# A change to a kernel

A Trainium2 kernel in raw Bass. Each change is traced through the code before it is run; then its result is given, and at the end why.

## The inputs

From the reference program:

~~~python
kernel_name = 'mk_macaron_d1_jaxref_r8_848dd0'
~~~

The reference program's inputs, by name, type and shape:

~~~text
L0_attn_x: float32 [8, 256, 128]
L0_attn_Wq: float32 [128, 128]
L0_attn_bq: float32 [128]
L0_attn_Wk: float32 [128, 32]
L0_attn_bk: float32 [32]
L0_attn_Wv: float32 [128, 32]
L0_attn_bv: float32 [32]
L0_attn_Wo: float32 [128, 128]
L0_attn_bo: float32 [128]
L0_ffn_Wqkv: float32 [6, 128, 3072]
L0_ffn_q_scale: float32 [6, 64]
L0_ffn_k_scale: float32 [6, 64]
L0_ffn_Wo: float32 [6, 1024, 128]
L0_ffn_ln_g: float32 [6, 128]
L0_ffn_ln_b: float32 [6, 128]
L0_ffn_W1: float32 [6, 128, 682]
L0_ffn_b1: float32 [6, 682]
L0_ffn_W2: float32 [6, 341, 128]
L0_ffn_b2: float32 [6, 128]
~~~

## The kernel

This version passes the check below. Parts that the changes do not touch are left out, as marked.

~~~python
from contextlib import ExitStack
import numpy as np
import concourse.bass as bass
from concourse import mybir
F32 = mybir.dt.float32
F32R = mybir.dt.float32r
BF16 = mybir.dt.bfloat16
ALU = mybir.AluOpType
ACT = mybir.ActivationFunctionType
AX_X = mybir.AxisListType.X
P = 128
DIM = 128
DEPTH = 6
HEADS = 16
DIM_HEAD = 64
HALF = DIM_HEAD // 2
WINDOW = 32
# ... lines 18 to 20 left out
M_HEADS = 16
M_GROUPS = 4
M_DIM = DIM // M_HEADS
M_REP = M_HEADS // M_GROUPS
B = 8
T = 256
TOKENS = B * T
TILES = T // P
GH = 4
PAIRS = GH * DIM_HEAD // P
GCOLS = GH * DIM_HEAD
# ... lines 32 to 34 left out
KEYS = 2 * WINDOW
BAND = P + WINDOW
KPAD = T + WINDOW
CHUNK = 512
CHUNKS = TOKENS // CHUNK
FFN_ROWS = [128, 128, DIM_INNER - 256]
FFN_BLOCKS = len(FFN_ROWS)
MASKED = -1.0e30
LN_EPS = 1e-5
INV_NORM_MAX = 1e12
SQ_SCALE = 2.0**16
ACT_SET = "natural_log_exp_and_others"
GELU_SET = "gelu_and_others"
# ... lines 48 to 53 stand in the diff
    inv_freq = f(1.0) / np.power(f(10000.0), half / f(DIM_HEAD))
    t = np.arange(T, dtype=f)
    angle = (t[:, None] * inv_freq[None, :]).astype(f)
    base = ((half + f(0.4 * DIM_HEAD)) / f(1.4 * DIM_HEAD)).astype(f)
    power = ((t - f(T // 2)) / f(WINDOW // 2)).astype(f)
    scale = np.power(base[None, :], power[:, None]).astype(f)
    cos, sin = np.cos(angle), np.sin(angle)
    for_qk = (scale * f(QK_SCALE), f(1.0) / scale)
    own = np.stack([np.concatenate([cos * s, cos * s], 1) for s in for_qk], 1)
    partner = np.stack([np.concatenate([-sin * s, sin * s], 1) for s in for_qk], 1)
    rows = np.stack([own, partner], 1).reshape(TILES, P, 2, 2, DIM_HEAD).transpose(1, 2, 0, 3, 4)
    return np.ascontiguousarray(rows.astype(f))
def window_mask():
    a = np.arange(P)[:, None, None] % WINDOW
    window = np.arange(2)[None, :, None] * (P // WINDOW) + np.arange(P)[:, None, None] // WINDOW
    k = np.arange(KEYS)[None, None, :]
    seen = (k >= a) & (k <= a + WINDOW) & ((window > 0) | (k >= WINDOW))
    return np.where(seen, 0.0, MASKED).astype(np.float32)
def middle_rotary():
    f = np.float32
    freq = np.exp(-(np.arange(0, M_DIM, 2, dtype=f) / f(M_DIM)) * np.log(f(10000.0))).astype(f)
    angle = (np.arange(T, dtype=f)[:, None] * freq).astype(f)
    d = np.arange(P) % M_DIM
    cos, sin = np.cos(angle)[:, d // 2].T, np.sin(angle)[:, d // 2].T
# ... lines 78 to 84 stand in the diff
        "centre": (np.eye(P) - 1.0 / P).astype(f),
        "average": np.full((P, P), 1.0 / P, f),
        "rotary": rotary_constants().reshape(P, -1),
# ... lines 88 to 93 stand in the diff
    out = io["out"]
    values = constants()
    const_dram = {n: nc.inline_tensor(v, name="const_" + n).ap() for n, v in values.items()}
    with ExitStack() as ctx:
        def sb(name, shape, dt=F32):
            return ctx.enter_context(nc.sbuf_tensor(name, shape, dt))
        def sem(name):
            return ctx.enter_context(nc.semaphore(name))
        ps_pair = [ctx.enter_context(nc.psum_tensor(f"ps_pair{i}", [P, 2, 512], F32)) for i in range(4)]
        bank = [ps_pair[i // 2][:, i % 2, :] for i in range(8)]
        m_out = bank[0].rearrange("p (a n) -> p a n", a=2)[:, :, 0:M_HEADS * (M_DIM + 1)].rearrange("p a (h d) -> p a h d", d=M_DIM + 1)
        cst = {n: sb("c_" + n, list(v.shape)) for n, v in values.items()}
        ident = cst["identity"]
        rot = cst["rotary"][:, :].rearrange("p (r a n) -> p r a n", r=2, a=TILES)
        ident_bf = sb("ident_bf", [P, P], BF16)
        mask_bf = sb("mask_bf", [P, 2, KEYS], BF16)
        causal_bf = sb("causal_bf", [P, P], BF16)
# ... lines 111 to 132 left out
        rotated = sb("rotated", [P, TILES * 2 * GCOLS])
        qk_norm = sb("qk_norm", [P, TILES * 2 * GCOLS])
# ... lines 135 to 154 left out
        m_w = sb("m_w", [P, 4, P])
        m_wk = sb("m_wk", [P, 2 * M_GROUPS * M_DIM])
        m_wo = sb("m_wo", [P, DIM])
        m_bo = sb("m_bo", [P, 1])
        m_brow = sb("m_brow", [1, 4, P])
        m_bin = sb("m_bin", [1, P + 2 * M_GROUPS * M_DIM])
# ... lines 161 to 174 stand in the diff
            "consts_loaded", "x_loaded", "consts_ready", "m_loaded",
            "w_qkv_loaded", "w_o_loaded", "w_scale_loaded", "w_ln_loaded", "w_1_loaded", "w_2_loaded",
            "x_turned", "x_kept", "out_summed", "out_turned", "out_kept", "out_stored",
            "w_rounded", "w_split", "xs_ready", "xs_split", "tables_ready",
            "qk_ready", "v_ready", "qk_turned", "s_ready", "pt_ready", "pv_ready", "y_ready",
            "squared", "v_saved", "qk_kept", "exped", "lookback_saved", "pt_saved", "sqsum_logged", "rnorm_ready", "out_saved",
            "rotated_parts", "sqsum_ready", "qk_normed", "x_updated", "max_ready", "shifted_scores", "sum_ready", "prec_ready",
# ... lines 182 to 189 stand in the diff
                   for f in ("ln_in", "ln_mid", "ln_out")}
        def final_before(stack):
            return stack + 1
        def each_unit(engine, stack, unit):
            U0, G0 = stack * UNITS, stack * DEPTH
            for u in range(3):
                unit(U0 + u, u, G0, u)
            with engine.Fori(3, B) as u:
                unit(U0 + u, u, G0, 3)
            with engine.Fori(1, DEPTH) as layer:
                for u in range(3):
# ... lines 201 to 206 stand in the diff
            return isinstance(u, int) and u < units
        def ln_tensor(pe, q, src, started):
            def centre(c):
                pe.wait_ge(started[0], started[1] + (c + 1 if started[2] else 0))
                if c >= 2:
                    pe.wait_ge(q["scaled"], c - 1)
                pe.matmul(bank[c % 2], cst["centre"][:, :], src[:, c * CHUNK:(c + 1) * CHUNK],
# ... lines 214 to 221 left out
        def ln_scalar(act, q):
# ... lines 223 to 227 left out
            def rstd(c):
                act.wait_ge(q["var"], c + 1)
                if c >= 2:
                    act.wait_ge(q["scaled"], c - 1)
                act.activation(ln_rstd[:, c % 2, :], bank[2], ACT.Ln, bias=eps_col[:, 0:1]).then_inc(q["logged"], 1)
                act.wait_ge(q["logged"], c + 1)
                act.activation(ln_rstd[:, c % 2, :], ln_rstd[:, c % 2, :], ACT.Exp, scale=-0.5).then_inc(q["rstd"], 1)
            return square, rstd
        def ln_vector(dve, q, dst):
            for c in range(CHUNKS):
                dve.wait_ge(q["rstd"], c + 1)
                nc.vector.tensor_tensor(dst[:, c * CHUNK:(c + 1) * CHUNK], bank[c % 2], ln_rstd[:, c % 2, :], ALU.mult).then_inc(q["scaled"], 1)
# ... lines 240 to 247 left out
        def _(sp):
            for n in values:
                sp.dma_start(cst[n][:, :], const_dram[n]).then_inc(s["consts_loaded"], 16)
            x_in = io["L0_attn_x"].rearrange("b (h p) d -> p (b h) d", p=P)
            sp.dma_start(by_token[:, :].rearrange("p (n d) -> p n d", d=DIM), x_in).then_inc(s["x_loaded"], 16)
            def load_layer(G, final):
# ... lines 254 to 261 left out
                if final is not None:
                    sp.wait_ge(s["y_ready"], 2 * G * B)
# ... lines 264 to 296 left out
        def _(pe):
# ... lines 298 to 302 left out
            def proj_qk(N, g, first):
                if not (first and g == 0):
                    pe.wait_ge(s["rotated_parts"], N)
                for tile in range(TILES):
                    mm = split_product(bank[tile], tile, slice(g * 3 * GCOLS, g * 3 * GCOLS + 2 * GCOLS))
                mm.then_inc(s["qk_ready"], 1)
            def proj_v(N, g, first):
# ... lines 310 to 313 left out
                for tile in range(TILES):
                    mm = split_product(bank[6][:, tile * GCOLS:(tile + 1) * GCOLS], tile,
                                       slice(g * 3 * GCOLS + 2 * GCOLS, (g + 1) * 3 * GCOLS))
                mm.then_inc(s["v_ready"], 1)
            def turn_qk(N, saved):
# ... lines 319 to 321 left out
                for pair in range(PAIRS):
                    for i in range(2):
                        for tile in range(TILES):
                            at = ((tile * 2 + i) * PAIRS + pair) * P
                            mm = pe.transpose(bank[4 + pair][:, (i * TILES + tile) * P:(i * TILES + tile + 1) * P], qk_norm[:, at:at + P], ident[:, :])
                mm.then_inc(s["qk_turned"], 1)
            def scores(N, g, first):
                if not (first and g == 1):
                    pe.wait_ge(s["shifted_scores"], N - 1)
                pe.matmul(bank[3].rearrange("p (f h k) -> p f h k", f=2, h=GH), ident_bf[:, :],
                          mask_bf[:, :, :].unsqueeze(2).broadcast_to((P, 2, GH, KEYS)), start=True, stop=False,
                          skip_group_check=True)
# ... lines 334 to 357 left out
            def attend(N, g, values):
# ... lines 359 to 361 left out
                for pair in range(PAIRS):
                    for hf in range(2):
                        for odd in range(2):
# ... lines 365 to 367 left out
                            if hf == 0:
                                mm = pe.matmul(to[:, 0:BAND], v, bandT[:, h, 0:BAND], start=True, stop=False, skip_group_check=True)
                            else:
                                mm = pe.matmul(to[:, P:T], v, bandT[:, h, BAND:BAND + P], start=False, stop=True, skip_group_check=True)
                mm.then_inc(s["pv_ready"], 1)
            def project_half(half, saved, turned):
# ... lines 374 to 376 left out
                for i in range(n):
                    c = half * n + i
                    mm = pe.matmul(bank[7][:, T:2 * T], wo[:, c, :], outT[:, c, :], start=(i == 0), stop=(i == n - 1))
# ... lines 380 to 388 left out
            def feed_gates(U, u, G, updated, turned):
# ... lines 390 to 394 left out
                for m, rows in enumerate(FFN_ROWS):
                    o = DIM_INNER + m * P
                    mm = pe.matmul(f_at[m][0:rows, :], w1[:, o:o + rows], f_norm[:, :], start=True, stop=True)
                mm.then_inc(s["f_gates"], 1)
            def feed_values(U):
                pe.wait_ge(s["f_gelued"], U - 1)
                for m, rows in enumerate(FFN_ROWS):
                    mm = pe.matmul(f_at[m][0:rows, :], w1[:, m * P:m * P + rows], f_norm[:, :], start=True, stop=True)
                mm.then_inc(s["f_values"], 1)
            def feed_down(U, u, G):
# ... lines 405 to 407 left out
                for m, rows in enumerate(FFN_ROWS):
                    mm = pe.matmul(f_at[0], w2[0:rows, m, :], f_h[0:rows, m, :], start=(m == 0), stop=(m == FFN_BLOCKS - 1))
                mm.then_inc(s["f_y"], 1)
            def stack_body(stack):
                def unit(U, u, G, lag):
                    feed = lag >= 2
                    first = lag == 0
                    for g in range(GROUPS):
                        N = U * GROUPS + g
                        stage = stages(g, lag)
                        if g == 0:
                            pe.wait_ge(s["xs_split"], U + stack + 1)
                        if old_weights(u, 1):
                            pe.wait_ge(s["w_split"], G * GROUPS + g + 1)
                        proj_qk(N, g, first)
                        if g == 3 and feed:
                            feed_gates(U, u, G, 2 * U - 1, N - 3)
                        if g == 2 and feed:
                            feed_variance(U)
                        if stage[1]:
                            turn_qk(N, stage[4])
                        if stage[4]:
                            attend(N, g, N)
                        if g == 0 and lag >= 2:
                            if not old_weights(u, 2):
                                pe.wait_ge(s["w_o_loaded"], (G + 1) * 16)
                            project_half(1, N - 4, N - 3)
                        if g == 1 and lag >= 3:
                            feed_down(U, u, G)
                        if g == 2 and lag >= 1:
                            if not old_weights(u, 1):
                                pe.wait_ge(s["w_o_loaded"], (G + 1) * 16)
                            project_half(0, N - 4, N - 3)
                        if g == 3 and feed:
                            feed_values(U)
                        proj_v(N, g, first)
                        if stage[1]:
                            scores(N, g, first)
                        if stage[3]:
                            read = None
                            if g == 0 and lag >= 2:
                                read = (s["x_updated"], 2 * U - 2)
                            elif g == 2 and lag >= 1:
                                read = (s["x_updated"], 2 * U - 1)
                            elif g == 3 and feed:
                                read = (s["f_mixed"], U - 1)
                            turn_probs(N, g, read)
                        if g == 1 and feed:
                            feed_centre(U, final_before(stack) + U - 2)
# ... lines 457 to 487 left out
            for c in range(CHUNKS):
                for i in range(4):
                    t = c * 4 + i
                    mm = pe.transpose(bank[4 + c][:, i * P:(i + 1) * P], by_token[:, t * P:(t + 1) * P], ident[:, :])
                mm.then_inc(s["x_turned"], 1)
            one_behind(*ln_tensor(pe, ln_sems["ln_in"], baseT, (s["x_kept"], 0, True)))
            pe.wait_ge(s["consts_ready"], 1)
            stack_body(0)
            one_behind(*ln_tensor(pe, ln_sems["ln_mid"], baseT, (s["out_summed"], 0, True)))
            pe.wait_ge(s["m_prepared"], 1)
            for i in range(4):
                mm = pe.matmul(bank[3][:, i:i + 1], m_brow[:, i, :], ones_row[:, 0:1], start=True, stop=True)
# ... lines 500 to 570 stand in the diff
                pe.wait_ge(s["out_summed"], CHUNKS + c + 1)
                for i in range(4):
                    t = c * 4 + i
                    mm = pe.transpose(bank[4 + c][:, i * P:(i + 1) * P], baseT[:, t * P:(t + 1) * P], ident[:, :])
                mm.then_inc(s["out_turned"], 1)
        @block.scalar
        def _(act):
            def copy_shifted(u):
                nc.scalar.copy(xs_hi[0:64, :], xT[0:64, bass.ds(u * T, T)])
                nc.scalar.copy(xs_hi[64:P, 1:T], xT[64:P, bass.ds(u * T, T - 1)]).then_inc(s["xs_ready"], 1)
            def keep_qk(N, g, first):
# ... lines 582 to 587 left out
                nc.scalar.copy(kblock[64:P, :, 1, WINDOW:KPAD], turned[64:P, :, T:2 * T]).then_inc(s["qk_kept"], 1)
            def save_out(N, g, projected):
# ... lines 590 to 593 left out
                nc.scalar.copy(outT[:, 2 * gp:2 * gp + 2, :].rearrange("p a t -> p (a t)"), bank[6]).then_inc(s["out_saved"], 1)
            def save_turned(N, used):
                act.wait_ge(s["pt_ready"], N - 2)
                if used is not None:
                    act.wait_ge(s["pv_ready"], used)
                nc.scalar.copy(bandT[:, :, P:BAND], bank[7][:, 0:P].rearrange("p (h q) -> p h q", h=GH)).then_inc(s["lookback_saved"], 1)
                nc.scalar.copy(bandT[:, :, 0:P], bank[4].rearrange("p (h q) -> p h q", h=GH))
                nc.scalar.copy(bandT[:, :, BAND:BAND + P], bank[5].rearrange("p (h q) -> p h q", h=GH)).then_inc(s["pt_saved"], 1)
            def exponentials(N, g):
                act.wait_ge(s["shifted_scores"], N - 1)
                own = probs[:, g % 2, :, :]
                nc.scalar.activation(own, own, ACT.Exp).then_inc(s["exped"], 1)
            def save_values(N, g):
                act.wait_ge(s["v_ready"], N + 1)
                nc.scalar.copy(vals[:, g, :, :].rearrange("p a n -> p (a n)"), bank[6]).then_inc(s["v_saved"], 1)
            def inverse_norms(N, first):
# ... lines 610 to 612 left out
                nc.scalar.activation(rnorm[:, :], sqsum[:, :], ACT.Ln, scale=SQ_SCALE).then_inc(s["sqsum_logged"], 1)
                act.wait_ge(s["sqsum_logged"], N + 1)
                nc.scalar.activation(rnorm[:, :], rnorm[:, :], ACT.Exp, scale=-0.5,
                                     bias=rnorm_col[:, 0:1]).then_inc(s["rnorm_ready"], 1)
            def round_weights(G, g):
# ... lines 618 to 620 left out
                nc.scalar.copy(w_hi[:, cols], wqkv[:, cols]).then_inc(s["w_rounded"], 1)
# ... lines 622 to 624 left out
            def feed_rstd(U):
                act.wait_ge(s["f_var"], U - 1)
                nc.scalar.activation(f_rstd[:, :], bank[2][:, T:2 * T], ACT.Ln, bias=eps_col[:, 0:1]).then_inc(s["f_logged"], 1)
                act.wait_ge(s["f_logged"], U - 1)
                nc.scalar.activation(f_rstd[:, :], f_rstd[:, :], ACT.Exp, scale=-0.5).then_inc(s["f_rstd_ready"], 1)
# ... lines 630 to 637 left out
            def unit(U, u, G, lag):
                feed = lag >= 2
                first = lag == 0
                new_layer = old_weights(u, 1)
                for g in range(GROUPS):
                    N = U * GROUPS + g
                    stage = stages(g, lag)
                    if new_layer and g == 0:
                        round_weights(G, 0)
                    act.wait_ge(s["qk_ready"], N + 1)
                    if not (first and g == 0):
                        act.wait_ge(s["sqsum_ready"], N)
                    nc.scalar.activation(squares[:, :].rearrange("p (a n) -> p a n", a=TILES), ps_pair[0][:, :, :],
                                         ACT.Square).then_inc(s["squared"], 1)
                    if new_layer and g < GROUPS - 1:
                        round_weights(G, g + 1)
                    if feed and g == 3:
                        feed_gelu(U, u, G)
                    if stage[1]:
                        keep_qk(N, g, first)
                    if stage[4]:
                        save_out(N, g, {0: 2 * U - 3, 2: 2 * U - 2}.get(g) if lag >= 2 else None)
                    if stage[2] and not (feed and g == 3):
                        exponentials(N, g)
                    if feed and g == 2:
                        feed_rstd(U)
                    if g < 3:
                        inverse_norms(N, first and g == 0)
                        if feed and g == 2:
                            nc.scalar.preload_act_table_set(GELU_SET)
                        save_values(N, g)
                    else:
                        if feed:
                            nc.scalar.preload_act_table_set(ACT_SET)
                        act.wait_ge(s["v_ready"], N + 1)
                        copy_shifted((u + 1) % B)
                        inverse_norms(N, False)
                        if feed:
                            exponentials(N, g)
                    if stage[3]:
                        save_turned(N, N - 3 if stage[4] else None)
                    if feed and g == 1:
                        feed_square(U)
            def stack_body(stack):
# ... lines 682 to 700 left out
                save_turned(N + 2, N - 1)
                save_out(N + 3, 3, None)
                feed_square(U + 1)
                feed_rstd(U + 1)
                feed_gelu(U + 1, 1, G)
            act.wait_ge(s["consts_ready"], 1)
            one_behind(*ln_scalar(act, ln_sems["ln_in"]))
# ... lines 708 to 743 stand in the diff
        def _(dve):
            def tables(G0):
                dve.wait_ge(s["w_scale_loaded"], G0 * 16 + 16)
                for n, tab in enumerate((tab_a, tab_b)):
                    last = nc.vector.tensor_tensor(tab[:, :, :], rot[:, n, :, :], qk_rows[:, n:n + 1, :].broadcast_to((P, TILES, 2 * DIM_HEAD)), ALU.mult)
                last.then_inc(s["tables_ready"], 1)
                dve.wait_ge(s["tables_ready"], G0 + 1)
            def split_weights(G):
                cols = slice(0, 3 * GCOLS)
                dve.wait_ge(s["w_rounded"], G * GROUPS + 1)
                nc.vector.tensor_tensor(w_lo[:, cols], wqkv[:, cols], w_hi[:, cols].bitcast(F32), ALU.subtract).then_inc(s["w_split"], 1)
            heads = "p (n h d) -> p n h d"
            def sum_exponentials(N, g, used):
# ... lines 757 to 759 left out
                nc.vector.tensor_reduce(psum_row[:, :], probs[:, g % 2, :, :], AX_X, ALU.add).then_inc(s["sum_ready"], 1)
# ... lines 761 to 764 left out
            def norm_qk(N, turned):
# ... lines 766 to 770 left out
                nc.vector.scalar_tensor_tensor(out=qk_norm[:, :].rearrange(by_head, d=DIM_HEAD),
                                               in0=rnorm[:, :].unsqueeze(2).broadcast_to((P, TILES * 2 * GH, DIM_HEAD)), scalar=INV_NORM_MAX,
                                               in1=rotated[:, :].rearrange(by_head, d=DIM_HEAD),
                                               op0=ALU.min, op1=ALU.mult).then_inc(s["qk_normed"], 1)
            def shift_scores(N, g, placed):
                dve.wait_ge(s["s_ready"], N)
                sc = bank[3].rearrange("p (i k) -> p i k", k=KEYS)
                nc.vector.tensor_reduce(nmax[:, :], sc, AX_X, ALU.max, negate=True).then_inc(s["max_ready"], 1)
# ... lines 779 to 781 left out
                nc.vector.tensor_tensor(probs[:, (g - 1) % 2, :, :], sc, nmax[:, :].unsqueeze(2).broadcast_to((P, 2 * GH, KEYS)),
                                        ALU.add).then_inc(s["shifted_scores"], 1)
            def update_x(count, u):
                dve.wait_ge(s["y_ready"], count)
                at = xT[:, bass.ds(u * T, T)]
                nc.vector.tensor_tensor(at, bank[7][:, T:2 * T], at, ALU.add).then_inc(s["x_updated"], 1)
# ... lines 788 to 790 left out
            def feed_scale(U, u, G):
# ... lines 792 to 794 left out
                nc.vector.scalar_tensor_tensor(out=f_norm[:, :], in0=bank[2][:, 0:T], scalar=ln_cols[:, 0:1], in1=f_rstd[:, :],
                                               op0=ALU.mult, op1=ALU.mult).then_inc(s["f_scaled"], 1)
                dve.wait_ge(s["f_scaled"], U - 1)
                nc.vector.tensor_scalar(f_norm[:, :], f_norm[:, :], ln_cols[:, 1:2], None, ALU.add).then_inc(s["f_normed"], 1)
# ... lines 799 to 814 left out
            def stack_body(stack):
                def unit(U, u, G, lag):
                    feed = lag >= 2
                    first = lag == 0
                    for g in range(GROUPS):
# ... lines 820 to 834 left out
                        for half in range(2):
                            own, partner = (slice(x * HALF, (x + 1) * HALF) for x in (half, 1 - half))
                            part = nc.vector.tensor_tensor(b4[:, :, :, own], qk[:, :, :, partner],
# ... lines 838 to 889 left out
            def add_half(stack):
                dve.wait_ge(s["f_x"], final_before(stack) + (stack + 1) * UNITS)
                for c in range(CHUNKS):
                    at = slice(c * CHUNK, (c + 1) * CHUNK)
                    nc.vector.scalar_tensor_tensor(out=baseT[:, at], in0=xT[:, at], scalar=0.5, in1=baseT[:, at],
                                                   op0=ALU.mult, op1=ALU.add).then_inc(s["out_summed"], 1)
# ... lines 896 to 911 left out
            ln_vector(dve, ln_sems["ln_in"], xT)
            dve.wait_ge(ln_sems["ln_in"]["scaled"], CHUNKS)
# ... lines 914 to 916 left out
            ln_vector(dve, ln_sems["ln_mid"], xT)
            dve.wait_ge(s["m_loaded"], 16 * 8)
            pairs = "p (n two) -> p n two"
            for to, frm in ((m_w[:, 1, :], m_w[:, 0, :]), (m_brow[:, 1, :], m_bin[:, 0:128])):
                t2, f2 = to.rearrange(pairs, two=2), frm.rearrange(pairs, two=2)
# ... lines 922 to 924 left out
            for rows, to, frm in ((P, m_w, m_wk[:, 0:32]), (1, m_brow, m_bin[:, 128:160])):
                for rep in range(M_REP):
                    t3 = to[:, 2, :].rearrange("p (g r d) -> p g r d", r=M_REP, d=M_DIM)[:, :, rep, :]
                    s3 = to[:, 3, :].rearrange("p (g r d) -> p g r d", r=M_REP, d=M_DIM)[:, :, rep, :]
                    f3 = frm.rearrange("p (g d) -> p g d", d=M_DIM)
                    nc.vector.tensor_copy(t3, f3)
# ... lines 931 to 989 stand in the diff
            stack_body(1)
            add_half(1)
            for c in range(CHUNKS):
                dve.wait_ge(s["out_turned"], c + 1)
                nc.vector.tensor_copy(by_token[:, c * CHUNK:(c + 1) * CHUNK], bank[4 + c]).then_inc(s["out_kept"], 1)
        @block.gpsimd
        def _(pool):
            def split_weights(G, g):
                cols = slice(g * 3 * GCOLS, (g + 1) * 3 * GCOLS)
# ... lines 999 to 1005 left out
            def place_probs(N, g, summed, used):
# ... lines 1007 to 1010 left out
                for j in range(P // WINDOW):
                    r = slice(j * WINDOW, (j + 1) * WINDOW)
                    to = nc.gpsimd.tensor_tensor(band[r, g % 2, :, j * WINDOW:j * WINDOW + KEYS], probs[r, g % 2, :, :],
                                                 prec[r, g % 2, :].unsqueeze(2).broadcast_to((WINDOW, 2 * GH, KEYS)), ALU.mult)
                to.then_inc(s["band_ready"], 1)
            def unit(stack, U, u, G, lag):
                new_layer = old_weights(u, 1)
                for g in range(GROUPS):
                    N = U * GROUPS + g
                    stage = stages(g, lag)
                    if stage[3]:
                        pool.wait_ge(s["band_ready"], N - 2)
                    if new_layer and g < GROUPS - 1:
                        split_weights(G, g + 1)
                    pool.wait_ge(s["rotated_parts"], N + 1)
                    if stage[1]:
                        pool.wait_ge(s["qk_normed"], N)
                    nc.gpsimd.tensor_tensor(rotated[:, :], rot_a[:, :], rot_b[:, :], ALU.add).then_inc(s["rotated_ready"], 1)
                    if g == GROUPS - 1:
                        pool.wait_ge(s["rotated_ready"], N + 1)
                        split_shifted(U + stack + 1, (u + 1) % B)
                        pool.wait_ge(s["xs_split"], U + stack + 2)
                    if stage[2]:
                        if new_layer and g < GROUPS - 1:
                            pool.wait_ge(s["w_split"], G * GROUPS + g + 2)
                        place_probs(N, g, N + 1, N - 3 if stage[4] else None)
# ... lines 1037 to 1059 left out
    for part in range(2):
# ... lines 1061 to 1077 left out
~~~

## The check

Each version is built for the chip and then run in the instruction-level simulator with its race detector on. The run must end, and the outputs must be finite and agree with the reference within bounds. A version can fail by a data race, a semaphore race, a deadlock, NaN or inf, wrong values, a read of memory that it has not written, or a refusal by the build. The simulator fills memory that was never written with NaN and refuses most reads of bytes that still belong to an earlier tile. The race detector takes semaphore waits and drains, with what follows from them, as order. Queue order serves between TensorE's matmuls and transposes, except in the row-tile case below; on another engine it does not order a compute instruction's write after an earlier compute instruction's read, whatever the distance. It also counts as data races, when nothing orders them, two engines on one PSUM bank and 32-partition quadrant, reads included; two matmuls from different row tiles of one tiling mode into one bank and quadrant; and two Pool instructions in which different Q7 cores both read or both write the same 16 partitions, the cores being counted from each operand's start partition. A wait on an engine's compute instruction covers its earlier compute instructions. Most reads of SBUF or PSUM bytes last written under another tensor's name are refused, padding included.

## Change 1, to the kernel above

~~~diff
--- before.py
+++ after.py
@@ -48,6 +48,9 @@
 LN2 = 0.6931471805599453
 M_CHUNK_HEADS = 4
 M_CHUNKS = M_HEADS // M_CHUNK_HEADS
+def chunk_heads(c):
+    first = c // 2 * 2
+    return [(first + b, c % 2 * 2 + j) for b in range(2) for j in range(2)]
 def rotary_constants():
     f = np.float32
     half = np.arange(0, DIM_HEAD, 2, dtype=f)
@@ -78,7 +81,8 @@
     return np.ascontiguousarray(np.stack([cos, np.where(d % 2 == 0, -1.0, 1.0)[:, None] * sin], 1).astype(f))
 def constants():
     f = np.float32
-    own_head = (np.arange(P)[:, None] // M_DIM == np.arange(M_HEADS)[None, :]).astype(f)
+    own_head = np.where(np.arange(P)[:, None] // M_DIM % M_REP == np.arange(M_REP)[None, :], M_DIM**-0.5, 0.0).astype(f)
+    own_group = (np.arange(P)[:, None] // (M_REP * M_DIM) == np.arange(M_GROUPS)[None, :]).astype(f)
     causal = np.where(np.arange(P)[None, :] <= np.arange(P)[:, None], 0.0, MASKED).astype(f)
     return {
         "identity": np.eye(P, dtype=f),
@@ -88,6 +92,7 @@
         "mask": window_mask().reshape(P, -1),
         "m_rotary": middle_rotary().reshape(P, -1),
         "own_head": own_head,
+        "own_group": own_group,
         "causal": causal,
     }
 def build_macaron(nc, io):
@@ -161,14 +166,15 @@
         ones_row = sb("ones_row", [1, T])
         m_h = sb("m_h", [P, T])
         m_rot = rot_a[:, :]
-        m_rope = sb("m_rope", [P, 2, T])
-        m_kblock = sb("m_kblock", [P, M_HEADS, T])
-        m_v = sb("m_v", [P, 2, M_GROUPS, M_DIM + 1])
+        m_rope = sb("m_rope", [P, 2, 2, T])
+        m_qblock = sb("m_qblock", [P, 2, M_GROUPS, T])
+        m_kblock = sb("m_kblock", [P, 2, M_REP, T])
+        m_v = sb("m_v", [P, 2, 2, M_GROUPS, M_DIM + 1])
         m_bcol = sb("m_bcol", [P, 4])
-        m_nmax = sb("m_nmax", [P, M_CHUNK_HEADS])
+        m_nmax = sb("m_nmax", [P, 2, M_CHUNK_HEADS])
         m_rec = sb("m_rec", [P, 2 * M_HEADS])
         m_e = [x[:, :].rearrange("p (h t) -> p h t", h=M_CHUNK_HEADS) for x in (rot_b, squares)]
-        m_pT = rotated[:, :].rearrange("p (k h q) -> p k h q", k=2, h=M_CHUNK_HEADS)
+        m_pT = [x[:, :].rearrange("p (k h q) -> p k h q", k=2, h=M_CHUNK_HEADS) for x in (rotated, qk_norm)]
         m_o = sb("m_o", [P, 2, DIM])
         m_oT = sb("m_oT", [P, T])
         s = {n: sem(n) for n in (
@@ -182,8 +188,8 @@
             "rotated_ready", "band_ready",
             "f_copied", "f_centred", "f_squared", "f_var", "f_logged", "f_rstd_ready", "f_scaled", "f_normed",
             "f_gates", "f_gelued", "f_values", "f_mixed", "f_y", "f_x",
-            "m_copied", "m_qk", "m_parts", "m_roped", "m_kblocked", "m_vdone", "m_vsaved",
-            "m_bturned", "m_bsaved", "m_scores", "m_maxed", "m_shifted", "m_exped", "m_recd",
+            "m_copied", "m_k", "m_q", "m_kparts", "m_qparts", "m_kroped", "m_qroped", "m_qblocked", "m_kblocked", "m_vdone", "m_vsaved",
+            "m_bturned", "m_bsaved", "m_scores", "m_maxed", "m_exped", "m_recd",
             "m_turned", "m_tsaved", "m_pv", "m_osaved", "m_oturned", "m_otsaved", "m_y", "m_x", "m_prepared",
         )}
         ln_sems = {f: {n: sem(f"{f}_{n}") for n in ("centred", "squared", "var", "logged", "rstd", "scaled")}
@@ -201,6 +207,14 @@
                     unit(U0 + layer * B + u, u, G0 + layer, 3)
                 with engine.Fori(3, B) as u:
                     unit(U0 + layer * B + u, u, G0 + layer, 3)
+        def each_sequence(engine, unit):
+            for u in range(2):
+                unit(u, u, u == 0, False)
+            with engine.Fori(1, B // 2 - 1) as pair:
+                for parity in range(2):
+                    unit(pair * 2 + parity, parity, False, False)
+            for u in range(B - 2, B):
+                unit(u, u % 2, False, u == B - 1)
         def stages(g, lag):
             return [lag >= 1 or g >= k for k in range(5)]
         def old_weights(u, units):
@@ -500,71 +514,126 @@
             mm.then_inc(s["m_bturned"], 1)
             pe.wait_ge(s["m_bsaved"], 1)
             pe.wait_ge(ln_sems["ln_mid"]["scaled"], CHUNKS)
-            def mid_unit(u):
-                C0 = u * 2 * M_CHUNKS
+            def m_project_k(u, first):
                 pe.wait_ge(s["m_copied"], u + 1)
-                for i in range(2):
-                    for v in range(2):
-                        mm = pe.matmul(bank[i][:, v * T:(v + 1) * T], m_w[:, 2 * i + v, :], m_h[:, :], start=True, stop=True)
-                mm.then_inc(s["m_qk"], 1)
-                pe.wait_ge(s["m_parts"], u + 1)
+                if first is None:
+                    pe.wait_ge(s["m_qparts"], u)
+                elif not first:
+                    pe.wait_ge(s["m_x"], u - 1)
+                for v in range(2):
+                    mm = pe.matmul(bank[1][:, v * T:(v + 1) * T], m_w[:, 2 + v, :], m_h[:, :], start=True, stop=True)
+                mm.then_inc(s["m_k"], 1)
+            def m_project_v(u):
+                pe.wait_ge(s["m_kparts"], u + 1)
                 for hf in range(2):
                     to = bank[1][:, hf * 32:(hf + 1) * 32]
                     pe.matmul(to, m_h[:, hf * P:(hf + 1) * P], m_wk[:, 32:64], start=True, stop=False)
                     mm = pe.matmul(to, ones_row[:, 0:P], m_bin[:, 160:192], start=False, stop=True)
                 mm.then_inc(s["m_vdone"], 1)
-                def m_scores(i):
-                    hf, c = i // M_CHUNKS, i % M_CHUNKS
-                    nk = (hf + 1) * P
-                    t = ps_pair[1 + i % 2]
-                    if hf == 0:
-                        pe.wait_ge(s["m_kblocked"], u * M_CHUNKS + c + 1)
-                    if i >= 2:
-                        pe.wait_ge(s["m_shifted"], C0 + i - 1)
-                    for b in range(2):
-                        h = c * M_CHUNK_HEADS + 2 * b
-                        to = t[:, b, :].rearrange("p (h k) -> p h k", h=2)
-                        pe.matmul(to[:, :, 0:nk], m_rope[:, 0, hf * P:(hf + 1) * P], m_kblock[:, h:h + 2, 0:nk],
-                                  start=True, stop=False, skip_group_check=True)
-                        mm = pe.matmul(to[:, :, hf * P:nk], ident_bf[:, :], causal_bf[:, :].unsqueeze(1).broadcast_to((P, 2, P)),
-                                       start=False, stop=True, skip_group_check=True)
-                    mm.then_inc(s["m_scores"], 1)
-                def m_turn(i):
-                    hf, c = i // M_CHUNKS, i % M_CHUNKS
-                    pe.wait_ge(s["m_exped"], C0 + i + 1)
-                    if i >= 1:
-                        pe.wait_ge(s["m_tsaved"], C0 + i)
-                    for kb in range(hf + 1):
-                        for h in range(M_CHUNK_HEADS):
-                            mm = pe.transpose(ps_pair[3][:, kb, h * P:(h + 1) * P], m_e[i % 2][:, h, kb * P:(kb + 1) * P], ident[:, :])
-                    mm.then_inc(s["m_turned"], 1)
-                def m_attend(i):
-                    hf, c = i // M_CHUNKS, i % M_CHUNKS
-                    pe.wait_ge(s["m_tsaved"], C0 + i + 1)
-                    pe.wait_ge(s["m_vsaved"], u + 1)
-                    for h in range(M_CHUNK_HEADS):
-                        head = c * M_CHUNK_HEADS + h
-                        gr = head // M_REP
-                        for kb in range(hf + 1):
-                            mm = pe.matmul(m_out[:, hf, head, :], m_pT[:, kb, h, :], m_v[:, kb, gr, :], start=(kb == 0), stop=(kb == hf))
-                    mm.then_inc(s["m_pv"], 1)
-                for i in range(2 * M_CHUNKS + 2):
-                    if i < 2 * M_CHUNKS:
-                        m_scores(i)
-                    if 1 <= i <= 2 * M_CHUNKS:
-                        m_turn(i - 1)
-                    if i >= 2:
-                        m_attend(i - 2)
+            def m_project_q(u):
+                pe.wait_ge(s["m_vsaved"], u + 1)
+                for v in range(2):
+                    mm = pe.matmul(bank[1][:, v * T:(v + 1) * T], m_w[:, v, :], m_h[:, :], start=True, stop=True)
+                mm.then_inc(s["m_q"], 1)
+            def m_turn_out(u, q_read):
                 pe.wait_ge(s["m_osaved"], u + 1)
+                if q_read is not None:
+                    pe.wait_ge(s["m_qparts"], q_read)
                 for hf in range(2):
                     mm = pe.transpose(bank[1][:, hf * P:(hf + 1) * P], m_o[:, hf, :], ident[:, :])
                 mm.then_inc(s["m_oturned"], 1)
+            def m_project_out(u):
                 pe.wait_ge(s["m_otsaved"], u + 1)
                 pe.matmul(bank[1][:, T:2 * T], m_wo[:, :], m_oT[:, :], start=True, stop=True).then_inc(s["m_y"], 1)
-            mid_unit(0)
-            with pe.Fori(1, B) as u:
-                pe.wait_ge(s["m_x"], u)
-                mid_unit(u)
+            def m_attend_head(n, u, parity, i, first):
+                blocks = i // M_CHUNKS + 1
+                h, kb = n // blocks, n % blocks
+                g, r = chunk_heads(i % M_CHUNKS)[h]
+                mm = pe.matmul(m_out[:, blocks - 1, g * M_REP + r, :], m_pT[i % 2][:, kb, h, :], m_v[:, parity, kb, g, :],
+                               start=(kb == 0), stop=(kb == blocks - 1), skip_group_check=True)
+                if n == M_CHUNK_HEADS * blocks - 1:
+                    mm.then_inc(s["m_pv"], 1)
+            def m_scores(u, parity, i, first, between):
+                K = u * 2 * M_CHUNKS + i
+                hf, c = i // M_CHUNKS, i % M_CHUNKS
+                nk = (hf + 1) * P
+                t = ps_pair[1 + i % 2]
+                if i == 0:
+                    pe.wait_ge(s["m_qblocked"], u + 1)
+                    pe.wait_ge(s["m_kblocked"], u + 1)
+                if not first or i >= 2:
+                    pe.wait_ge(s["m_exped"], K - 1)
+                heads = chunk_heads(c)
+                early = between is not None and between[2] >= M_CHUNKS
+                if early:
+                    pe.wait_ge(s["m_tsaved"], K - 2)
+                for j in range(2):
+                    for b in range(2):
+                        g, r = heads[2 * b + j]
+                        pe.matmul(t[:, b, j * T:j * T + nk], m_qblock[:, parity, g, hf * P:(hf + 1) * P],
+                                  m_kblock[:, parity, r, 0:nk], start=True, stop=False, skip_group_check=True)
+                        if early:
+                            m_attend_head(2 * j + b, *between)
+                for b in range(2):
+                    mm = pe.matmul(t[:, b, :].rearrange("p (h k) -> p h k", h=2)[:, :, hf * P:nk], ident_bf[:, :],
+                                   causal_bf[:, :].unsqueeze(1).broadcast_to((P, 2, P)), start=False, stop=True, skip_group_check=True)
+                mm.then_inc(s["m_scores"], 1)
+            def m_turn(u, i, first, between):
+                K = u * 2 * M_CHUNKS + i
+                pe.wait_ge(s["m_exped"], K + 1)
+                if not first or i >= 1:
+                    pe.wait_ge(s["m_tsaved"], K)
+                n = 0
+                if between is not None:
+                    early = between[2] >= M_CHUNKS
+                    if between[2] == 0:
+                        pe.wait_ge(s["m_vsaved"], between[0] + 1)
+                        if not between[3]:
+                            pe.wait_ge(s["m_osaved"], between[0])
+                    n = M_CHUNK_HEADS if early else 0
+                for kb in range(i // M_CHUNKS + 1):
+                    for h in range(M_CHUNK_HEADS):
+                        mm = pe.transpose(ps_pair[3][:, kb, h * P:(h + 1) * P], m_e[i % 2][:, h, kb * P:(kb + 1) * P], ident[:, :])
+                        if between is not None and kb == 0:
+                            m_attend_head(n + h, *between)
+                mm.then_inc(s["m_turned"], 1)
+            def mid_unit(u, parity, first, last):
+                n = 2 * M_CHUNKS
+                for i in range(n):
+                    if i >= 3:
+                        between = (u, parity, i - 3, first)
+                    else:
+                        between = None if first else (u - 1, 1 - parity, n - 3 + i, False)
+                    m_scores(u, parity, i, first, between)
+                    if i >= 1:
+                        m_turn(u, i - 1, first, between)
+                    elif not first:
+                        m_turn(u - 1, n - 1, False, between)
+                    if i == 1 and not last:
+                        m_project_k(u + 1, None if first else False)
+                    if i == 2 and not last:
+                        m_project_v(u + 1)
+                    if i == 3 and not last:
+                        m_project_q(u + 1)
+                    if i == 4 and not first:
+                        m_turn_out(u - 1, None if last else u + 2)
+                    if i == 5 and not first:
+                        m_project_out(u - 1)
+            m_project_k(0, True)
+            m_project_v(0)
+            m_project_q(0)
+            each_sequence(pe, mid_unit)
+            u, n = B - 1, 2 * M_CHUNKS
+            pe.wait_ge(s["m_tsaved"], u * n + n - 2)
+            for h in range(M_CHUNK_HEADS):
+                m_attend_head(h, u, u % 2, n - 3, False)
+            m_turn(u, n - 1, False, (u, u % 2, n - 3, False))
+            for i in (n - 2, n - 1):
+                pe.wait_ge(s["m_tsaved"], u * n + i + 1)
+                for h in range(2 * M_CHUNK_HEADS):
+                    m_attend_head(h, u, u % 2, i, False)
+            m_turn_out(u, None)
+            m_project_out(u)
             one_behind(*ln_tensor(pe, ln_sems["ln_out"], baseT, (s["m_x"], B, False)))
             stack_body(1)
             for c in range(CHUNKS):
@@ -708,36 +777,57 @@
             stack_body(0)
             nc.scalar.preload_act_table_set(ACT_SET)
             one_behind(*ln_scalar(act, ln_sems["ln_mid"]))
-            def mid_unit(u):
-                C0 = u * 2 * M_CHUNKS
-                act.wait_ge(ln_sems["ln_mid"]["scaled"], CHUNKS)
+            def m_copy(u, first):
+                if not first:
+                    act.wait_ge(s["m_q"], u)
                 nc.scalar.copy(m_h[:, :], xT[:, bass.ds(u * T, T)]).then_inc(s["m_copied"], 1)
+            def m_save_values(u, parity):
                 act.wait_ge(s["m_vdone"], u + 1)
-                nc.scalar.copy(m_v[:, :, :, 0:M_DIM].rearrange("p a g d -> p (a g) d"),
+                nc.scalar.copy(m_v[:, parity, :, :, 0:M_DIM].rearrange("p a g d -> p (a g) d"),
                                bank[1][:, 0:64].rearrange("p (n d) -> p n d", d=M_DIM)).then_inc(s["m_vsaved"], 1)
-                def exponentials(i):
-                    nk = (i // M_CHUNKS + 1) * P
-                    act.wait_ge(s["m_shifted"], C0 + i + 1)
-                    nc.scalar.activation(m_e[i % 2][:, :, 0:nk], m_e[i % 2][:, :, 0:nk], ACT.Exp,
-                                         scale=float(1.0 / np.sqrt(M_DIM))).then_inc(s["m_exped"], 1)
-                def save_turned(i):
-                    hf = i // M_CHUNKS
-                    act.wait_ge(s["m_turned"], C0 + i + 1)
-                    if i >= 1:
-                        act.wait_ge(s["m_pv"], C0 + i)
-                    nc.scalar.copy(m_pT[:, 0:hf + 1, :, :].rearrange("p k h q -> p k (h q)"),
-                                   ps_pair[3][:, 0:hf + 1, :]).then_inc(s["m_tsaved"], 1)
-                for i in range(2 * M_CHUNKS + 1):
-                    if i < 2 * M_CHUNKS:
-                        exponentials(i)
-                    if i >= 1:
-                        save_turned(i - 1)
+            def m_exponentials(u, i, first):
+                K = u * 2 * M_CHUNKS + i
+                nk = (i // M_CHUNKS + 1) * P
+                act.wait_ge(s["m_maxed"], K + 1)
+                if not first or i >= 2:
+                    act.wait_ge(s["m_turned"], K - 1)
+                for h in range(M_CHUNK_HEADS):
+                    e = nc.scalar.activation(m_e[i % 2][:, h, 0:nk], ps_pair[1 + i % 2][:, h // 2, h % 2 * T:h % 2 * T + nk],
+                                             ACT.Exp, bias=m_nmax[:, i % 2, h:h + 1])
+                e.then_inc(s["m_exped"], 1)
+            def m_save_turned(u, i, first):
+                K = u * 2 * M_CHUNKS + i
+                hf = i // M_CHUNKS
+                act.wait_ge(s["m_turned"], K + 1)
+                if not first or i >= 2:
+                    act.wait_ge(s["m_pv"], K - 1)
+                nc.scalar.copy(m_pT[i % 2][:, 0:hf + 1, :, :].rearrange("p k h q -> p k (h q)"),
+                               ps_pair[3][:, 0:hf + 1, :]).then_inc(s["m_tsaved"], 1)
+            def m_save_out(u):
                 act.wait_ge(s["m_oturned"], u + 1)
                 nc.scalar.copy(m_oT[:, :], bank[1][:, 0:T]).then_inc(s["m_otsaved"], 1)
-            mid_unit(0)
-            with act.Fori(1, B) as u:
-                act.wait_ge(s["m_x"], u)
-                mid_unit(u)
+            def mid_unit(u, parity, first, last):
+                n = 2 * M_CHUNKS
+                for i in range(n):
+                    if i == 0 and not last:
+                        m_copy(u + 1, False)
+                    m_exponentials(u, i, first)
+                    if i >= 1:
+                        m_save_turned(u, i - 1, first)
+                    elif not first:
+                        m_save_turned(u - 1, n - 1, False)
+                    if i == 2 and not last:
+                        m_save_values(u + 1, 1 - parity)
+                    if i == 4 and not first:
+                        m_save_out(u - 1)
+            act.wait_ge(ln_sems["ln_mid"]["scaled"], CHUNKS)
+            act.wait_ge(s["m_prepared"], 1)
+            m_copy(0, True)
+            m_save_values(0, 0)
+            each_sequence(act, mid_unit)
+            u = B - 1
+            m_save_turned(u, 2 * M_CHUNKS - 1, False)
+            m_save_out(u)
             one_behind(*ln_scalar(act, ln_sems["ln_out"]))
             stack_body(1)
         @block.vector
@@ -931,59 +1021,72 @@
                     for a in range(2):
                         last = nc.vector.tensor_copy(s3.rearrange("p g (n two) -> p g n two", two=2)[:, :, :, a],
                                                      f3.rearrange("p g (n two) -> p g n two", two=2)[:, :, :, 1 - a])
-            nc.vector.memset(m_v[:, :, :, M_DIM:M_DIM + 1], 1.0)
+            nc.vector.memset(m_v[:, :, :, :, M_DIM:M_DIM + 1], 1.0)
             last.then_inc(s["m_prepared"], 1)
             dve.wait_ge(s["m_bturned"], 1)
             nc.vector.tensor_copy(m_bcol[:, :], bank[3][:, 0:4]).then_inc(s["m_bsaved"], 1)
             dve.wait_ge(s["m_bsaved"], 1)
-            def mid_unit(u):
-                C0 = u * 2 * M_CHUNKS
-                dve.wait_ge(s["m_qk"], u + 1)
-                for i in range(2):
-                    for v in range(2):
-                        n = 2 * i + v
-                        part = nc.vector.scalar_tensor_tensor(out=m_rot[:, n * T:(n + 1) * T], in0=bank[i][:, v * T:(v + 1) * T],
-                                                              scalar=m_bcol[:, n:n + 1], in1=cst["m_rotary"][:, v * T:(v + 1) * T],
-                                                              op0=ALU.add, op1=ALU.mult)
-                part.then_inc(s["m_parts"], 1)
-                dve.wait_ge(s["m_parts"], u + 1)
+            def m_rotate(u, parity, i, name):
+                dve.wait_ge(s["m_" + name], u + 1)
+                for v in range(2):
+                    n = 2 * i + v
+                    part = nc.vector.scalar_tensor_tensor(out=m_rot[:, n * T:(n + 1) * T], in0=bank[1][:, v * T:(v + 1) * T],
+                                                          scalar=m_bcol[:, n:n + 1], in1=cst["m_rotary"][:, v * T:(v + 1) * T],
+                                                          op0=ALU.add, op1=ALU.mult)
+                part.then_inc(s["m_" + name + "parts"], 1)
+                dve.wait_ge(s["m_" + name + "parts"], u + 1)
                 parts = m_rot.rearrange("p (i v t) -> p i v t", i=2, v=2)
-                nc.vector.tensor_tensor(m_rope[:, :, :], parts[:, :, 0, :], parts[:, :, 1, :], ALU.add).then_inc(s["m_roped"], 1)
-                dve.wait_ge(s["m_roped"], u + 1)
-                def keys_by_head(c):
-                    heads = slice(c * M_CHUNK_HEADS, (c + 1) * M_CHUNK_HEADS)
-                    nc.vector.tensor_tensor(m_kblock[:, heads, :], m_rope[:, 1:2, :].broadcast_to((P, M_CHUNK_HEADS, T)),
-                                            cst["own_head"][:, heads].unsqueeze(2).broadcast_to((P, M_CHUNK_HEADS, T)),
-                                            ALU.mult).then_inc(s["m_kblocked"], 1)
-                keys_by_head(0)
-                for i in range(2 * M_CHUNKS):
-                    nk = (i // M_CHUNKS + 1) * P
-                    if i + 1 < M_CHUNKS:
-                        keys_by_head(i + 1)
-                    dve.wait_ge(s["m_scores"], C0 + i + 1)
-                    sc = ps_pair[1 + i % 2][:, :, :].rearrange("p a (h k) -> p (a h) k", h=2)[:, :, 0:nk]
-                    if i >= 1:
-                        dve.wait_ge(s["m_shifted"], C0 + i)
-                    nc.vector.tensor_reduce(m_nmax[:, :], sc, AX_X, ALU.max, negate=True).then_inc(s["m_maxed"], 1)
-                    dve.wait_ge(s["m_maxed"], C0 + i + 1)
-                    if i >= 2:
-                        dve.wait_ge(s["m_turned"], C0 + i - 1)
-                    nc.vector.tensor_tensor(m_e[i % 2][:, :, 0:nk], sc, m_nmax[:, :].unsqueeze(2).broadcast_to((P, M_CHUNK_HEADS, nk)),
-                                            ALU.add).then_inc(s["m_shifted"], 1)
-                dve.wait_ge(s["m_pv"], C0 + 2 * M_CHUNKS)
+                nc.vector.tensor_tensor(m_rope[:, parity, i, :], parts[:, i, 0, :], parts[:, i, 1, :], ALU.add).then_inc(s["m_" + name + "roped"], 1)
+            def m_keys_by_head(u, parity):
+                dve.wait_ge(s["m_kroped"], u + 1)
+                nc.vector.tensor_tensor(m_kblock[:, parity, :, :], m_rope[:, parity, 1:2, :].broadcast_to((P, M_REP, T)),
+                                        cst["own_head"][:, :].unsqueeze(2).broadcast_to((P, M_REP, T)), ALU.mult).then_inc(s["m_kblocked"], 1)
+            def m_queries_by_group(u, parity):
+                dve.wait_ge(s["m_qroped"], u + 1)
+                nc.vector.tensor_tensor(m_qblock[:, parity, :, :], m_rope[:, parity, 0:1, :].broadcast_to((P, M_GROUPS, T)),
+                                        cst["own_group"][:, :].unsqueeze(2).broadcast_to((P, M_GROUPS, T)), ALU.mult).then_inc(s["m_qblocked"], 1)
+            def m_maxima(u, i):
+                K = u * 2 * M_CHUNKS + i
+                dve.wait_ge(s["m_scores"], K + 1)
+                sc = ps_pair[1 + i % 2][:, :, :].rearrange("p a (h k) -> p (a h) k", h=2)[:, :, 0:(i // M_CHUNKS + 1) * P]
+                nc.vector.tensor_reduce(m_nmax[:, i % 2, :], sc, AX_X, ALU.max, negate=True).then_inc(s["m_maxed"], 1)
+            def m_outputs(u, first):
+                dve.wait_ge(s["m_pv"], (u + 1) * 2 * M_CHUNKS)
                 nc.vector.reciprocal(m_rec[:, :].rearrange("p (a h) -> p a h", a=2), m_out[:, :, :, M_DIM]).then_inc(s["m_recd"], 1)
+                if not first:
+                    dve.wait_ge(s["m_oturned"], u)
                 dve.wait_ge(s["m_recd"], u + 1)
                 for hf in range(2):
                     o = nc.vector.tensor_tensor(m_o[:, hf, :].rearrange("p (h d) -> p h d", d=M_DIM), m_out[:, hf, :, 0:M_DIM],
                                                 m_rec[:, hf * M_HEADS:(hf + 1) * M_HEADS].unsqueeze(2).broadcast_to((P, M_HEADS, M_DIM)), ALU.mult)
                 o.then_inc(s["m_osaved"], 1)
+            def m_add(u):
                 dve.wait_ge(s["m_y"], u + 1)
                 at = baseT[:, bass.ds(u * T, T)]
                 nc.vector.scalar_tensor_tensor(out=at, in0=bank[1][:, T:2 * T], scalar=m_bo[:, 0:1], in1=at,
                                                op0=ALU.add, op1=ALU.add).then_inc(s["m_x"], 1)
-            mid_unit(0)
-            with dve.Fori(1, B) as u:
-                mid_unit(u)
+            def mid_unit(u, parity, first, last):
+                for i in range(2 * M_CHUNKS):
+                    m_maxima(u, i)
+                    if i == 1 and not last:
+                        m_rotate(u + 1, 1 - parity, 1, "k")
+                    if i == 2 and not first:
+                        m_outputs(u - 1, isinstance(u, int) and u == 1)
+                    if i == 2 and not last:
+                        m_keys_by_head(u + 1, 1 - parity)
+                    if i == 5 and not first:
+                        m_add(u - 1)
+                    if i == 3 and not last:
+                        m_rotate(u + 1, 1 - parity, 0, "q")
+                    if i == 4 and not last:
+                        m_queries_by_group(u + 1, 1 - parity)
+            m_rotate(0, 0, 1, "k")
+            m_keys_by_head(0, 0)
+            m_rotate(0, 0, 0, "q")
+            m_queries_by_group(0, 0)
+            each_sequence(dve, mid_unit)
+            m_outputs(B - 1, False)
+            m_add(B - 1)
             ln_vector(dve, ln_sems["ln_out"], xT)
             dve.wait_ge(ln_sems["ln_out"]["scaled"], CHUNKS)
             dve.sem_inc(s["f_x"], 1)
~~~

### Trace

1. The diff in order.
 - `chunk_heads(c)` is new: four (group, rep) pairs per chunk.
 - `own_head` shrinks to [P, 4] and takes the 8**-0.5 scale. `own_group` [P, 4] is new, as a constant.
 - SBUF: `m_rope` gains a parity dimension. `m_qblock` [P,2,4,256] is new. `m_kblock` becomes [P,2,4,256]. `m_v` and `m_nmax` are doubled. `m_pT` becomes a pair over `rotated` and `qk_norm`.
 - Semaphores: `m_qk`, `m_parts`, `m_roped` and `m_shifted` go. `m_k`, `m_q`, `m_kparts`, `m_qparts`, `m_kroped`, `m_qroped` and `m_qblocked` come.
 - `each_sequence` is new: units 0 and 1, a loop over pairs 1 and 2 (units 2 to 5), then 6 and 7.
 - PE: projections of the next sequence in bank 1, scores in banks 2 to 5, transposes in banks 6 and 7, attention in bank 0, output turn and projection of the previous sequence in bank 1.
 - ACT: `Exp` straight from PSUM with bias `m_nmax`, with copies pipelined over sequences.
 - DVE: rotate, block, maxima, outputs and add, pipelined.

2. Shapes and space. `m_rope` grows by 2 KiB and `m_qblock` adds 8 KiB, while `m_kblock` falls from 16 to 8 KiB. Net growth is a little over 2 KiB per partition. The total cannot be formed because declarations are left out.

3. Does the factored score give the right head? Partition p belongs to head p // 8. `m_qblock` keeps p // 32 == g, and `m_kblock` keeps (p // 8) % 4 == r. Their product keeps head 4g + r only, scaled once by `M_DIM**-0.5`. `chunk_heads(0)` is (0,0),(0,1),(1,0),(1,1), `chunk_heads(1)` has reps 2 and 3 of the same groups, and chunks 2 and 3 do the same for groups 2 and 3. All 16 heads appear once. ACT reads head h at bank h // 2, column h % 2 * T, which matches `t[:, b, j * T...]` with h = 2b + j.

4. Prologue. `m_project_k(0, True)` waits `m_copied` >= 1, and ACT gives that in `m_copy(0, True)`. DVE `m_rotate(0, 0, 1, "k")` gives `m_kparts` = 1, so `m_project_v(0)` runs. ACT `m_save_values(0, 0)` gives `m_vsaved` = 1, so `m_project_q(0)` runs. DVE then gives `m_qparts` = 1, `m_qblocked` = 1 and `m_kblocked` = 1. The ones column of `m_v` is written by the memset over both parities, before any attention read. The prologue moves.

5. Unit 0 (`first` True). Scores 0 and 1 need no earlier exp. At i = 1, `m_turn(0, 0, ...)` waits `m_exped` >= 1, which ACT gives after `m_maxed` >= 1. Then `m_project_k(1, None)` waits `m_copied` >= 2 and `m_qparts` >= 1. ACT calls `m_copy(1, False)` at i = 0 behind `m_q` >= 1, which is met. At i = 2 V of sequence 1 follows `m_kparts` >= 2, which DVE gives in its i = 1 slot. At i = 3 Q follows `m_vsaved` >= 2, given by ACT at i = 2. `m_turn_out` and `m_project_out` are both skipped, being under `not first`. Unit 0 can end with `m_y` = 0 and `m_x` = 0.

6. Unit 1 (`first` False, `last` False). At i = 0 the scores wait `m_qblocked` >= 2 and `m_kblocked` >= 2, both given by DVE in unit 0. `m_exped` >= 7 (K = 8) is given by ACT. `m_turn(0, 7, ...)` waits `m_exped` >= 8 and `m_tsaved` >= 7; ACT gives turn 6's save at its unit 0, i = 7. At i = 1 PE issues the scores and the turn, then `m_project_k(2, False)`.

7. Can that projection start? Its lines are `elif not first:` and `pe.wait_ge(s["m_x"], u - 1)`, with the argument u = 2, so it needs `m_x` >= 1. `m_x` is incremented in `m_add(u)`, whose first line is `dve.wait_ge(s["m_y"], u + 1)`. The first such call is `m_add(0)`, in DVE's unit 1 at i == 5, needing `m_y` >= 1. `m_y` is incremented by `m_project_out`, and the first call is `if i == 5 and not first: m_project_out(u - 1)`, that is PE's own unit 1 at i = 5.

8. So PE at unit 1, i = 1 waits on an increment that needs PE at unit 1, i = 5. PE executes its stream in order, so it cannot reach the later slot. Could a different printed increment raise `m_x`? The printed total agrees with none: `ln_tensor` for `ln_out` waits `(s["m_x"], B, False)`, and `m_add` runs for sequences 0 to 7, exactly B times. A middle trip confirms the mismatch: at unit u, i = 1, adds up to sequence u - 2 can have run, a count of u - 1, while the wait asks for (u + 1) - 1 = u. The wait is one sequence too far on. This is certain on every schedule.

9. The other engines behind it. DVE passes maxima for i = 0 and i = 1 of unit 1, then waits in `m_rotate(2, 1 - parity, 1, "k")` for `m_k` >= 3, which has reached 2. ACT gets through its second exp and then waits on `m_maxed` for the third. Neither can release PE.

10. Remaining place: score accumulation. For each j and b a matmul with `start=True` writes `t[:, b, j * T:j * T + nk]`. The j = 1 start falls in the same 2 KiB bank as j = 0. The Trainium skill on PSUM says the first-matmul flag clears the written bits over the whole bank for the quadrants written, and a later matmul without it overwrites where the bit is clear. The causal matmul with `start=False` would then replace the j = 0 diagonal blocks with the mask instead of adding to them. That gives finite wrong scores for half the heads, but a hung run never compares outputs.

11. Other bank 1 reuse. `m_turn_out(u - 1, u + 2)` waits `m_qparts` for the projected next sequence, whose count is u + 2 by unit u, i = 3. This count is right, in contrast to the one in step 7. `m_attend_head` puts kb = 0 and kb = 1 of a head next to each other within bank 0, with only other banks between, so its partial sums survive.

12. Ranking. The wait on `m_x` in `m_project_k(2, False)` is a cycle PE → DVE → PE that closes on the first unit after unit 0, on every schedule. The cleared bits of step 10 would spoil values, but only in a run that ends. The forecast is a hang in the second sequence of the middle block.

Verdict before the run: it deadlocks (chance of passing: 3 in 100).

### Result

The version deadlocked.

~~~text
DeadlockException: Deadlock detected!
simulate(): machine quiescent with 27 timeline(s) still parked — deadlock:
  core 0 I-10794: parked on SemWait { wait: SyncWait { sync_type: semaphore, id: 162, ant_name: Some("m_k"), wait_mode: sem_ge_imm, wait_value: Some(3), wait_reg: None }, receive_overhead_ns: 7 }
  core 0 I-12763: parked on SemWait { wait: SyncWait { sync_type: semaphore, id: 118, ant_name: Some("xs_ready"), wait_mode: sem_ge_imm, wait_value: Some(50), wait_reg: None }, receive_overhead_ns: 35 }
[cut]
~~~

## Trying a fix

Step 7 found the hang: the cut message parks a wait for `m_k` >= 3, DVE's rotation of sequence 2, behind PE's wait for `m_x` >= 1. The `m_x` count must fall by one. Step 10's slip needs mending too: only j = 0 may carry `start=True` in each score bank.

~~~diff
--- before.py
+++ after.py
@@ -520,5 +520,5 @@
                     pe.wait_ge(s["m_qparts"], u)
                 elif not first:
-                    pe.wait_ge(s["m_x"], u - 1)
+                    pe.wait_ge(s["m_x"], u - 2)
                 for v in range(2):
                     mm = pe.matmul(bank[1][:, v * T:(v + 1) * T], m_w[:, 2 + v, :], m_h[:, :], start=True, stop=True)
@@ -572,5 +572,5 @@
                         g, r = heads[2 * b + j]
                         pe.matmul(t[:, b, j * T:j * T + nk], m_qblock[:, parity, g, hf * P:(hf + 1) * P],
-                                  m_kblock[:, parity, r, 0:nk], start=True, stop=False, skip_group_check=True)
+                                  m_kblock[:, parity, r, 0:nk], start=(j == 0), stop=False, skip_group_check=True)
                         if early:
                             m_attend_head(2 * j + b, *between)
~~~

K of sequence u now waits for the add of sequence u - 3, the last reader of bank 1 from the output path. For u = 2 the count is 0, and `m_qblocked` >= 2 already covers the last rotation's read. The j = 1 score finds clear bits and overwrites, so the causal matmul adds to both heads. No space changes. The remaining risk is a race at the joins with left-out stack lines; the printed waits otherwise agree. Chance of passing: 86 in 100.

The patched version passed the check.

The run confirms that the pair of edits ends the deadlock and gives right values; it was not run on a chip. The patch cures the cycle: the new count still waits for the last output read of bank 1 and adds no order beyond that. It gives up no part of the change. The `start=(j == 0)` hunk was not run alone, so its need rests on the bank rule. The printed code shows no other place to mend.

## Why change 1 failed

The rule comes from the code: one engine's in-order stream must not need its own later instruction. Before the change, PE waited `m_x` >= u at the top of each sequence's loop body, when every earlier add could already have been reached. One matmul with `start=True` also wrote both heads of a score bank, so no second start cleared bits. The skill page on hangs lists an unsatisfiable set of semaphore waits as a cause, so a chip would hang too (not run).

The trace in hindsight. Steps 7 and 8 decided it, and step 9 gave the parked wait exactly. Recounted and confirmed: the unit u counts, the net growth of a little over 2 KiB and the head lists.

The first result settles the deadlock only. Step 10's second fault, the j = 1 `start=True` clearing the j = 0 bits before the shared causal matmul, was never run by itself; by the skill page on PSUM it holds. Step 2's total rests on left-out declarations.

To carry over. When a change pipelines work over sequences, count for each cross-engine wait how many increments can exist at that slot of the waiting engine's own stream, and run the first non-special sequence by hand.
